# A change to a kernel

A Trainium2 kernel in raw Bass. Each change is traced through the code before it is run; then its result is given, and at the end why.

## The inputs

From the reference program:

~~~python
kernel_name = 'mk_flamingo_gated_d2_seqx_r8_f5a1db'
~~~

The reference program's inputs, by name, type and shape:

~~~text
x: float32 [2, 256, 512]
ctx_4096: float32 [2, 512, 512]
mask_SxS2_bk0: bool [256, 512]
g_xattn: float32 [2]
g_ffn: float32 [2]
L0_xattn_x1_scale: float32 [1]
L0_xattn_x1_zp: float32 [1]
L0_xattn_x2_scale: float32 [1]
L0_xattn_x2_zp: float32 [1]
L0_ffn_W_base: float32 [512, 512]
L0_ffn_b_base: float32 [512]
L0_ffn_enc0: float32 [32, 512]
L0_ffn_enc1: float32 [8, 512]
L0_ffn_coefs0: float32 [3, 512, 32]
L0_ffn_coefs1: float32 [3, 512, 8]
L0_ffn_mask0: bool [3, 512, 32]
L0_ffn_mask1: bool [3, 512, 8]
L1_xattn_w_q: float32 [512, 512]
L1_xattn_w_k: float32 [128, 512]
L1_xattn_w_v: float32 [128, 512]
L1_xattn_w_out: float32 [512, 512]
L1_ffn_w_gate: float32 [1376, 512]
L1_ffn_w_up: float32 [1376, 512]
L1_ffn_w_down: float32 [512, 1376]
~~~

## The kernel

This version passes the check below. Parts that the changes do not touch are left out, as marked.

~~~python
from contextlib import ExitStack
import numpy as np
import concourse.bass as bass
from concourse import mybir
P = 128
B, SQ, SK, D = 2, 256, 512, 512
NT = B * SQ // P
KT = D // P
NH, DH, NG = 32, 16, 8
HG = NH // NG
ST = SK // P
NTERM = 6
KS = NTERM * DH
KM = KS + 3
FF = 1376
FT = -(-FF // P)
FCH = ((0, 512), (512, 512), (1024, FF - 1024))
HALF = 8 * P
NE, R0, R1 = 3, 32, 8
RR = R0 + R1
VW = 32
NCHUNK = NT * NG
NSC = NCHUNK // 4
ROUND = 12582912.0
HIDE = -(2.0 ** 127)
EPS = 1e-5
RSQRT_SEED = 519526879.0
F32, BF16, I32, U8, U32 = (mybir.dt.float32, mybir.dt.bfloat16, mybir.dt.int32, mybir.dt.uint8, mybir.dt.uint32)
ALU = mybir.AluOpType
ACT = mybir.ActivationFunctionType
AX = mybir.AxisListType
LN_PARTS = 6
LAG_T = 11
LAG_PV = 25
PRE = {
# ... lines 36 to 40 left out
POST = {
# ... lines 42 to 48 left out
BEFORE_LAST = {
# ... lines 50 to 56 left out
LAST = {
# ... lines 58 to 65 left out
TERNARY = {
# ... lines 67 to 71 left out
TERNARY_AT = (-8, 14, 36)
PREPARATION = [
    ("warm", 0, 0, 42), ("scalars",), ("warm", 0, 1, 98), ("xstats", 0), ("ln0", 0, 1), ("ln0", 0, 2), ("ln0", 0, 3),
    ("cquant", 0), ("ln0", 0, 4), ("ln0", 0, 5), ("ln0q", 0), ("q1T", 0), ("adapters",), ("csum", 0), ("r", 0),
    ("p", 0), ("vt",), ("ln1", 0, 0), ("ln1", 0, 1), ("ln1", 0, 2), ("ln1", 0, 3), ("ln1", 0, 4), ("xstats", 1),
    ("ln1", 0, 5), ("xstats", 3), ("xstats", 2), ("we",), ("hT", 0, 1), ("k", 0, 0), ("y0", 0, 0), ("bias", 0),
    ("y0", 0, 1), ("ln0", 1, 1), ("ln0", 1, 2), ("y0", 0, 2), ("y0", 0, 3), ("y0up", 0), ("ln2", 0, 0), ("ln2", 0, 1),
    ("k", 0, 1), ("k", 0, 2), ("ln2", 0, 2), ("k", 0, 3), ("ln2", 0, 3), ("v", 0, 0), ("ln0", 1, 3), ("ln2", 0, 4),
    ("ln2", 0, 5), ("ln0", 1, 4), ("hT", 0, 2), ("k", 1, 0), ("ln0", 1, 5), ("ln0q", 1), ("ln0r", 1), ("q", 0, 0),
    ("ln0", 2, 5), ("ksplit", 0), ("q", 0, 1), ("ln0q", 2), ("q", 0, 2), ("q1T", 1), ("q", 0, 3), ("ln0r", 2),
    ("k", 1, 1), ("ln0", 3, 5), ("v", 1, 0), ("v", 0, 1), ("cquant", 1), ("r", 1), ("qsplit", 0), ("v", 0, 2),
    ("ln0q", 3), ("p", 1), ("q1T", 2), ("ln0r", 3), ("mask",), ("v", 0, 3), ("csum", 1), ("k", 1, 2), ("r", 2),
    ("vcopy", 0), ("k", 1, 3), ("v", 1, 1), ("ksplit", 1), ("v", 1, 2), ("p", 2), ("v", 1, 3),
]
EARLY = {
    0: [("q1T", 3), ("vcopy", 1)], 2: [("r", 3)], 7: [("p", 3)],
}
CLAMPED = (2,)
OT_LAG = 5
S_BANKS, T_BANKS = 3, 2
def of_tile(stage, t):
    return (stage[0], t) + stage[1:]
def placed(table):
    return [(at, stage) for at, stages in table.items() for stage in stages]
def fillers():
    f = {}
    def put(at, stage):
        f.setdefault(at, []).append(stage)
    for sc in range(NSC):
        put(16 * sc + LAG_PV + OT_LAG, ("oT", sc))
    for at, stage in placed(EARLY):
        put(at, stage)
    for n in range(1, NT):
        for at, stage in placed(PRE):
            put(32 * (n - 1) + at, of_tile(stage, n))
    for t in range(NT):
        for at, stage in placed((POST, POST, BEFORE_LAST, LAST)[t]):
            put(32 * (t + 1) + at, of_tile(stage, t))
    for w, o in enumerate(TERNARY_AT):
        for at, stage in placed(TERNARY):
            if w or stage[0] != "fload":
                put(o + at, of_tile(stage, w))
    return f
def schedule():
    s = list(PREPARATION)
    f = fillers()
    steps = 4 * NCHUNK
    for j in range(min(f), max(max(f) + 1, steps)):
        if 0 <= j < steps:
            s.append(("s", j))
        if 4 <= j < steps + 4:
            s.append(("negmax", j // 4 - 1, j % 4))
        if (j - LAG_T + 1) % 4 == 0 and 0 <= (j - LAG_T + 1) // 4 < NCHUNK:
            s.append(("m", (j - LAG_T + 1) // 4))
        if 0 <= j - LAG_T < steps:
            s.append(("t", (j - LAG_T) // 4, (j - LAG_T) % 4))
        i = j - LAG_PV
        if i >= 0 and i % 16 < 4 and i // 16 < NSC:
            s.append(("pv", i // 16, i % 16))
        if i >= 4 and i % 16 == 4 and i // 16 < NSC:
            s.append(("oev", i // 16))
        if j == steps + LAG_T:
            s.append(("tail",))
        s += f.get(j, [])
    return s
def drain_stage(use):
    kind = use[0]
    other = {"k": "ksplit", "q": "qsplit", "v": "vcopy", "y0": "y0up", "y1": "y1up", "y2": "y2up", "o": "oev"}
    if kind in other:
        return (other[kind],) + use[1:]
    return {"we": ("we",), "g": ("gu",) + use[1:] + (0,), "u": ("hidden",) + use[1:]}.get(kind, use)
def psum_uses(stages):
    at = {stage: n for n, stage in enumerate(stages)}
    where, count, busy_until = {}, [0] * 8, [-1] * 8
    pool = list(range(8))
    def take(use, now, banks):
        i = min(banks, key=lambda b: busy_until[b])
        assert busy_until[i] < now or use[0] == "we", f"no bank is free for {use}"
        where[use] = (i, count[i])
        count[i] += 1
        busy_until[i] = at[drain_stage(use)]
    for now, stage in enumerate(stages):
        kind = stage[0]
        if kind == "s":
            if stage[1] == 0:
                pool = list(range(S_BANKS + T_BANKS, 8))
            take(stage, now, [stage[1] % S_BANKS])
        elif kind == "t":
            take(stage, now, [S_BANKS + (ST * stage[1] + stage[2]) % T_BANKS])
        elif kind == "m":
            take(stage, now, pool)
        elif kind == "pv" and stage[2] == 0:
            take(("o", stage[1]), now, pool)
        elif kind == "tail":
            pool = list(range(S_BANKS)) + list(range(S_BANKS + T_BANKS, 8))
        elif kind == "we":
            for k in range(KT):
                take(("we", k), now, pool)
        elif kind == "gu":
            take(("g", "u")[stage[3]:][:1] + stage[1:3], now, pool)
        elif kind in ("k", "v", "q", "y0", "y1", "y2"):
            if stage[2] == 0:
                take(stage[:2], now, pool)
        elif kind in ("warm", "vt", "csum", "q1T", "r", "p", "hT", "oT", "aT", "f1T", "f2T", "fscale"):
            take(stage, now, pool)
    return where
def gated_blocks_kernel(nc, x_in, ctx_in, ctxT_in, mask_in, scalars_in, wT_in, bias_in, enc_in, coef_in,
                        cmask_in, dft_in, wqT_in, wkvT_in, woT_in, wg_in, wu_in, wd_in, out):
    SCHEDULE = schedule()
    USE = psum_uses(SCHEDULE)
    ctx = ExitStack()
    with ctx:
        def sb(name, shape, dt):
            return ctx.enter_context(nc.sbuf_tensor(name, shape, dt))
        def sem(name):
            return ctx.enter_context(nc.semaphore(name))
        bank = [ctx.enter_context(nc.psum_tensor(f"bank{i}", [P, 512], F32)) for i in range(8)]
# ... lines 189 to 194 left out
        woT = sb("woT", [P, KT, D], F32)
        vp = sb("vp", [P, B * ST, NG, VW], F32)
        kst = sb("kst", [P, B, NG, SK], BF16)
        qst = sb("qst", [P, 2, NH, P], BF16)
        maskb = sb("maskb", [P, SQ // P, SK], BF16)
        ident_f = sb("ident_f", [P, P], F32)
        ident_b = sb("ident_b", [P, HG, P], BF16)
        ones_f = sb("ones_f", [P, P], F32)
        ones_b = sb("ones_b", [P, P], BF16)
# ... lines 204 to 244 left out
        unround = sb("unround", [P, 2], F32)
        mx = sb("mx", [P, 2, HG], F32)
        mr = sb("mr", [P, HG], F32)
        m3 = sb("m3", [P, 2, HG, 3], BF16)
        rec = sb("rec", [P, HG, 4], F32)
        fs = sb("fs", [P, 2, 12], F32)
        wsum = sb("wsum", [P, 3, 4], F32)
# ... lines 252 to 254 left out
        q_dram = [nc.dram_tensor(f"q_parts{t}", (3, DH, NH * P), BF16, kind="Internal").ap() for t in range(NT)]
        k_dram = [nc.dram_tensor(f"k_parts{b}", (3, DH, NG * SK), BF16, kind="Internal").ap() for b in range(B)]
# ... lines 257 to 260 left out
        ld_ctx0 = [sem(f"ctx0_loaded{k}") for k in range(KT)]
        ld_ctx1 = sem("ctx1_loaded")
        ld_ctxT = [sem(f"ctxT_loaded{b}") for b in range(B)]
        ld_ffn = [sem(f"ffn_loaded{w}") for w in range(3)]
        parts_stored = [sem(f"parts_stored{i}") for i in range(3)]
        k_stacked = [sem(f"k_stacked{b}") for b in range(B)]
        q_stacked = [sem(f"q_stacked{t}") for t in range(NT)]
        out_stored = sem("out_stored")
        consts_ready = sem("consts_ready")
        ones_ready = sem("ones_ready")
        kones_ready = sem("kones_ready")
        tanh_ready = sem("tanh_ready")
        scalars_ready = sem("scalars_ready")
        ctx_scaled = sem("ctx_scaled")
        ctx_rounded = sem("ctx_rounded")
        ctx_quantised = sem("ctx_quantised")
        unround_ready = sem("unround_ready")
        h0_ready = sem("h0_ready")
        h0_scaled = sem("h0_scaled")
        h0_rounded = sem("h0_rounded")
        first_added = sem("first_added")
        q1_ready = sem("q1_ready")
        h_ready = sem("h_ready")
        bias_added = sem("bias_added")
        bias_scaled = sem("bias_scaled")
        adapters_ready = sem("adapters_ready")
        mask_ready = sem("mask_ready")
        float_copied = sem("float_copied")
        remainder_ready = sem("remainder_ready")
        part2_ready = sem("part2_ready")
        part3_ready = sem("part3_ready")
        negmax_step = sem("negmax_step")
        negmax_ready = sem("negmax_ready")
        pv_done = sem("pv_done")
        hq_ready = sem("hq_ready")
        gate_squared = sem("gate_squared")
        hid_q_ready = sem("hid_q_ready")
        abs_done = sem("abs_done")
        dve_wsum = sem("wsum_ready")
        wscale_ready = sem("wscale_ready")
        w_scaled = sem("w_scaled")
        w_clamped = sem("w_clamped")
        ternary_ready = sem("ternary_ready")
        dve_step = sem("dve_step")
        pool_step = sem("pool_step")
        def free_bank(pe, use):
            i, before = USE[use]
            if before:
                pe.wait_ge(drained[i], before)
            return bank[i]
        def bank_at(pe, use, k):
            return free_bank(pe, use) if k == 0 else bank[USE[use][0]]
        def fill(use):
            return filled[USE[use][0]]
        def drain(use):
            return drained[USE[use][0]]
        def wait_filled(eng, use):
            i, before = USE[use]
            eng.wait_ge(filled[i], before + 1)
            return bank[i]
        def wait_drained(eng, use):
            i, before = USE[use]
            eng.wait_ge(drained[i], before + 1)
        def tb(t):
            return t // (SQ // P), t % (SQ // P)
        WFF = ((wg_in, KT * FF), (wu_in, KT * FF), (wd_in, FT * D))
        def piece(w, i):
            n = WFF[w][1] // 4
            return slice(i * n, (i + 1) * n)
        HT_ORDER = [s for s in SCHEDULE if s[0] == "hT"]
        HT_READER = {s: (("y0", s[1]) if s[2] == 1 else ("q", s[1])) for s in HT_ORDER}
        LN_H = [s for s in SCHEDULE if s[0] in ("ln1", "ln2") and s[2] == LN_PARTS - 1]
        SPLITS = [s for s in SCHEDULE if s[0] in ("ksplit", "qsplit")]
        block = ctx.enter_context(nc.Block())
        @block.sync
        def _(sp):
            sp.dma_start(x[:, 0, :], x_in[:, 0, :]).then_inc(ld_x[0], 16)
            for k in range(KT):
                sp.dma_start(ctx_n[:, 0, k], ctx_in[0, :, k]).then_inc(ld_ctx0[k], 16)
            sp.dma_start(coef, coef_in).then_inc(ld_coef, 16)
            sp.dma_start(cmask, cmask_in).then_inc(ld_coef, 16)
            sp.dma_start(dft, dft_in).then_inc(ld_dft, 16)
            sp.dma_start(enc, enc_in).then_inc(ld_enc, 16)
            sp.dma_start(wT[:, :, :], wT_in).then_inc(ld_wT, 16)
            sp.dma_start(bias[:, :], bias_in.partition_broadcast(P)).then_inc(ld_bias, 16)
            sp.dma_start(ctx_T[:, 0], ctxT_in[0]).then_inc(ld_ctxT[0], 16)
            sp.dma_start(wkvT, wkvT_in).then_inc(ld_wkv, 16)
            for t in range(1, NT):
                sp.dma_start(x[:, t, :], x_in[:, t, :]).then_inc(ld_x[t], 16)
            sp.dma_start(wqT[:, :, :], wqT_in).then_inc(ld_wq, 16)
            sp.dma_start(mask_u8, mask_in).then_inc(ld_mask, 16)
            sp.dma_start(ctx_T[:, 1], ctxT_in[1]).then_inc(ld_ctxT[1], 16)
            sp.dma_start(ctx_n[:, 1], ctx_in[1]).then_inc(ld_ctx1, 16)
            sp.dma_start(stage_w[:, 0:WFF[0][1]], WFF[0][0]).then_inc(ld_ffn[0], 16)
            sp.dma_start(woT[:, :, :], woT_in).then_inc(ld_wo, 16)
            for stage in SCHEDULE:
                kind = stage[0]
                if kind in ("ksplit", "qsplit"):
                    n, i = SPLITS.index(stage), stage[1]
                    dram, done = (k_dram[i], k_stacked[i]) if kind == "ksplit" else (q_dram[i], q_stacked[i])
                    for part in range(3):
                        if part == 0:
                            wait_drained(sp, (kind[0], i))
                        else:
                            sp.wait_ge((part2_ready, part3_ready)[part - 1], n + 1)
                        sp.dma_start(dram[part].rearrange("d (g n) -> g d n", g=NG),
                                     parts[:, part, :]).then_inc(parts_stored[part], 16)
                    if kind == "qsplit" and i >= 2:
                        wait_filled(sp, ("t", NG * (i - 2) + NG - 1, ST - 1))
                    if kind == "qsplit" and i == 1:
                        wait_filled(sp, ("we", KT - 1))
                        sp.wait_ge(mask_ready, SQ // P)
                    if kind == "ksplit":
                        for part in range(3):
                            sp.wait_ge(parts_stored[part], 16 * (n + 1))
                        for term, count in ((0, 3), (3, 2), (5, 1)):
                            sp.dma_start(kst[term * DH:(term + count) * DH, i, :, :],
                                         dram[0:count].rearrange("a d n -> (a d) n")).then_inc(done, 16)
                    else:
                        for part, (term, count) in enumerate(((0, 3), (3, 2), (5, 1))):
                            sp.wait_ge(parts_stored[part], 16 * (n + 1))
                            rows = dram[part]
                            src = bass.AP(tensor=rows.tensor, offset=rows.offset, ap=[[0, count]] + [list(a) for a in rows.ap])
                            sp.dma_start(qst[term * DH:(term + count) * DH, i % 2, :, :], src).then_inc(done, 16)
                elif kind == "y2up":
# ... lines 386 to 390 left out
        def _(pool):
# ... lines 392 to 396 left out
            pool.wait_ge(pool_step, 1)
            nc.gpsimd.affine_select(out=ident_f[:, :], in_=ident_f[:, :], compare_op=ALU.not_equal, fill=1.0, base=0,
                                    pattern=[[-1, P]], channel_multiplier=1).then_inc(pool_step, 1)
            pool.wait_ge(pool_step, 2)
            nc.gpsimd.tensor_copy(ident_b[:, 0, :], ident_f[:, :]).then_inc(consts_ready, 1)
            nc.gpsimd.tensor_copy(ident_b[:, 1, :], ident_f[:, :]).then_inc(consts_ready, 1)
            pool.wait_ge(consts_ready, 2)
            nc.gpsimd.tensor_copy(ident_b[:, 2:4, :].rearrange("p a b -> p (a b)").bitcast(U32),
                                  ident_b[:, 0:2, :].rearrange("p a b -> p (a b)").bitcast(U32)).then_inc(pool_step, 1)
            pool.wait_ge(pool_step, 3)
            for stage in SCHEDULE:
                kind = stage[0]
                if kind == "scalars":
# ... lines 410 to 414 left out
                    pool.wait_ge(kones_ready, 2)
                elif kind == "r" and stage[1]:
                    n = stage[1]
                    wait_drained(pool, ("csum", n // (SQ // P)))
                    pool.wait_ge(h0_ready, n)
                    nc.gpsimd.tensor_tensor(x[:, n, :], x[:, n, :], h2[:, :], ALU.add).then_inc(first_added, 1)
                elif kind == "p" and stage[1]:
                    n = stage[1]
                    wait_drained(pool, stage)
                    pool.wait_ge(first_added, 2 * n - 1)
                    nc.gpsimd.tensor_tensor(x[:, n, :], x[:, n, :], product[:, :], ALU.add).then_inc(first_added, 1)
                elif kind == "bias":
                    n = stage[1]
                    pool.wait_ge(h_ready, LN_H.index(("ln1", n, LN_PARTS - 1)) + 1)
                    pool.wait_ge(bias_scaled, 1)
                    if n:
                        pool.wait_ge(first_added, 2 * n)
                    else:
                        wait_drained(pool, ("p", 0))
                    nc.gpsimd.tensor_tensor(x[:, n, :], x[:, n, :], bias[:, :], ALU.add).then_inc(bias_added, 1)
# ... lines 435 to 438 left out
                elif kind == "fround":
# ... lines 440 to 443 left out
                    nc.gpsimd.tensor_scalar(stage_w[:, piece(w, i)], stage_w[:, piece(w, i)], wscale[:, w:w + 1], ROUND,
                                            ALU.mult, ALU.add).then_inc(w_scaled, 1)
                elif kind == "fternary" and stage[2] in CLAMPED:
                    w, i = stage[1:]
                    pool.wait_ge(w_clamped, len(CLAMPED) * w + CLAMPED.index(i) + 1)
                    nc.gpsimd.tensor_scalar(tern[w][:, piece(w, i)], stage_w[:, piece(w, i)], -ROUND, 1.0,
                                            ALU.add, ALU.mult).then_inc(ternary_ready, 1)
        @block.tensor
        def _(pe):
            mm, tr = nc.tensor.matmul, nc.tensor.transpose
            for stage in SCHEDULE:
                kind, t = stage[0], (stage[1] if len(stage) > 1 else 0)
                b, nt = tb(t)
                if kind == "warm":
                    pe.wait_ge(ones_ready, 2)
                    o = free_bank(pe, stage)
                    for n in range(stage[3]):
                        i = mm(o[:, 0:P], ones_b[:, :], ones_b[:, :], start=True, stop=True)
                        if n >= stage[3] - 2:
                            i.then_inc((fill(stage), drain(stage))[n - stage[3] + 2], 1)
                elif kind == "vt":
                    pe.wait_ge(adapters_ready, 1)
                    pe.wait_ge(ld_dft, 16)
                    o = free_bank(pe, stage)
                    for k in range(KT):
                        i = mm(o[0:RR, :], coef[:, k, 0, :], dft[:, k, :], start=(k == 0), stop=(k == KT - 1))
                    i.then_inc(fill(stage), 1)
                elif kind == "we":
                    pe.wait_ge(ld_enc, 16)
                    wait_drained(pe, ("vt",))
                    for k in range(KT):
                        o = free_bank(pe, ("we", k))
                        mm(o[:, :], enc[:, k * P:(k + 1) * P], vt_sb[:, :], start=True,
                           stop=True).then_inc(fill(("we", k)), 1)
                elif kind == "csum":
                    pe.wait_ge(ctx_quantised, KT * (t + 1))
                    o = free_bank(pe, stage)
                    for k in range(KT):
                        i = mm(o[:, :], ones_b[:, :], q2[:, t, k, :], start=(k == 0), stop=(k == KT - 1))
                    i.then_inc(fill(stage), 1)
                elif kind == "q1T":
                    pe.wait_ge(consts_ready, 1)
                    pe.wait_ge(q1_ready, t + 1)
                    o = free_bank(pe, stage)[:, 0:256].bitcast(BF16)
                    for k in range(KT):
                        i = tr(o[:, k * P:(k + 1) * P], q1[:, k * P:(k + 1) * P], ident_b[:, 0, :])
                    i.then_inc(fill(stage), 1)
                elif kind == "r":
                    wait_drained(pe, ("q1T", t))
                    o = free_bank(pe, stage)
                    for k in range(KT):
                        i = mm(o[:, 0:1], q1T[:, k, :], ones_b[:, 0:1], start=(k == 0), stop=(k == KT - 1))
                    i.then_inc(fill(stage), 1)
                elif kind == "p":
                    wait_drained(pe, ("q1T", t))
                    pe.wait_ge(ctx_quantised, KT * (b + 1))
                    o = free_bank(pe, stage)
                    for k in range(KT):
                        i = mm(o[:, :], q1T[:, k, :], q2[:, b, k, :], start=(k == 0), stop=(k == KT - 1))
                    i.then_inc(fill(stage), 1)
                elif kind == "hT":
                    pe.wait_ge(h_ready, HT_ORDER.index(stage) + 1)
                    o = free_bank(pe, stage)
                    for k in range(KT):
                        i = tr(o[:, k * P:(k + 1) * P], h[:, k * P:(k + 1) * P], ident_f[:, :])
                    i.then_inc(fill(stage), 1)
                elif kind == "y0":
                    k = stage[2]
# ... lines 512 to 514 left out
                    if t == 0:
                        wait_drained(pe, ("we", k))
                    i = mm(o[:, :], hT[:, k, :], wT[:, k, :], start=(k == 0), stop=(k == KT - 1))
                    if k == KT - 1:
                        i.then_inc(fill(("y0", t)), 1)
                elif kind == "q":
                    c = stage[2]
# ... lines 522 to 525 left out
                    for k in range(KT):
                        i = mm(o[:, c * P:(c + 1) * P], wqT[:, k, c * P:(c + 1) * P], hT[:, k, :],
                               start=(k == 0), stop=(k == KT - 1))
                    if c == KT - 1:
                        i.then_inc(fill(("q", t)), 1)
                elif kind == "k":
                    k = stage[2]
                    o = bank_at(pe, ("k", t), k)
                    if k == 0:
                        pe.wait_ge(ld_wkv, 16)
                        pe.wait_ge(ld_ctxT[t], 16)
                    i = mm(o[:, :], wkvT[:, 0, k, :], ctx_T[:, t, k, :], start=(k == 0), stop=(k == KT - 1))
                    if k == KT - 1:
                        i.then_inc(fill(("k", t)), 1)
                elif kind == "v":
                    c = stage[2]
                    o = bank_at(pe, ("v", t), c)
                    for k in range(KT):
                        i = mm(o[:, c * P:(c + 1) * P], ctx_T[:, t, k, c * P:(c + 1) * P], wkvT[:, 1, k, :],
                               start=(k == 0), stop=(k == KT - 1))
                    if c == ST - 1:
                        i.then_inc(fill(("v", t)), 1)
                elif kind == "fscale":
                    pe.wait_ge(dve_wsum, t + 1)
                    o = free_bank(pe, stage)
                    mm(o[:, 0:1], ones_f[:, :], wtot[:, t:t + 1], start=True, stop=True).then_inc(fill(stage), 1)
                elif kind == "s":
                    j = stage[1]
                    tile, g, hh = j // 32, j // 4 % NG, j % 4
                    if j % 32 == 0:
                        pe.wait_ge(q_stacked[tile], 16 * 3)
                        pe.wait_ge(k_stacked[tb(tile)[0]], 16 * 3)
                    o = free_bank(pe, stage)
                    mm(o[:, :], qst[0:KS, tile % 2, g * HG + hh, :], kst[0:KS, tb(tile)[0], g, :], start=True,
                       stop=True).then_inc(fill(stage), 1)
                elif kind == "m":
                    c = stage[1]
                    pe.wait_ge(negmax_ready, c + 1)
                    o = free_bank(pe, stage)
                    for hh in range(HG):
                        i = mm(o[KS:KM, hh * P:(hh + 1) * P], m3[:, c % 2, hh, :], ident_b[:, 0, :], start=True, stop=True)
                    i.then_inc(fill(stage), 1)
                elif kind == "t":
                    c, s = stage[1:]
                    tile, g = c // NG, c % NG
                    b, nt = tb(tile)
                    if s == 0:
                        wait_drained(pe, ("m", c))
                        if c == 0:
                            pe.wait_ge(kones_ready, 2)
                            pe.wait_ge(pool_step, 3)
                            pe.wait_ge(mask_ready, SQ // P)
                    o = free_bank(pe, stage)
                    mm(o[:, :], kst[0:KM, b, g, s * P:(s + 1) * P],
                       qst[0:KM, tile % 2, g * HG:(g + 1) * HG, :], start=True, stop=False)
                    mm(o[:, :], maskb[:, nt, s * P:(s + 1) * P], ident_b[:, :, :], start=False,
                       stop=True).then_inc(fill(stage), 1)
                elif kind == "pv":
                    sc, s = stage[1:]
                    b = tb(sc // 2)[0]
                    if s == 0:
                        wait_drained(pe, ("v", b))
                        o = free_bank(pe, ("o", sc))
                    o = bank[USE[("o", sc)][0]]
                    wait_drained(pe, ("t", 4 * sc + 3, s))
                    for gi in range(4):
                        i = mm(o[gi * VW:(gi + 1) * VW, :], vp[:, b * ST + s, (sc % 2) * 4 + gi, :], pt[:, gi, s, :],
                               start=(s == 0), stop=(s == ST - 1))
                    i.then_inc(pv_done if s < ST - 1 else fill(("o", sc)), 1)
                elif kind == "oT":
                    sc = stage[1]
                    wait_drained(pe, ("o", sc))
                    o = free_bank(pe, stage)
                    for hh in range(HG):
                        i = tr(o[:, hh * P:(hh + 1) * P], o_sb[:, hh * P:(hh + 1) * P], ident_f[:, :])
                    i.then_inc(fill(stage), 1)
                elif kind == "aT":
                    half = stage[2]
                    wait_drained(pe, ("oT", 2 * t + half))
                    o = free_bank(pe, stage)
                    for k in range(2 * half, 2 * half + 2):
                        i = tr(o[:, k * P:(k + 1) * P], attn[:, k * P:(k + 1) * P], ident_f[:, :])
                    i.then_inc(fill(stage), 1)
                elif kind == "y1":
                    k = stage[2]
                    o = bank_at(pe, ("y1", t), k)
                    if k % 2 == 0:
                        wait_drained(pe, ("aT", t, k // 2))
                        pe.wait_ge(ld_wo, 16)
                    i = mm(o[:, :], aT[:, k, :], woT[:, k, :], start=(k == 0), stop=(k == KT - 1))
                    if k == KT - 1:
                        i.then_inc(fill(("y1", t)), 1)
                elif kind == "f1T":
                    pe.wait_ge(hq_ready, t + 1)
                    o = free_bank(pe, stage)[:, 0:256].bitcast(BF16)
                    for k in range(KT):
                        i = tr(o[:, k * P:(k + 1) * P], hq[:, k * P:(k + 1) * P], ident_b[:, 0, :])
                    i.then_inc(fill(stage), 1)
                elif kind == "gu":
                    c0, n = FCH[stage[2]]
                    w = stage[3]
                    use = ("gu"[w],) + stage[1:3]
# ... lines 628 to 630 left out
                    for k in range(KT):
                        i = mm(o[:, 0:n], hqT[:, k, :], tern[w][:, k * FF + c0:k * FF + c0 + n], start=(k == 0),
                               stop=(k == KT - 1))
                    i.then_inc(fill(use), 1)
                elif kind == "f2T":
                    k0, k1 = ((0, HALF // P), (HALF // P, FT))[stage[2]]
                    pe.wait_ge(hid_q_ready, 2 * t + stage[2] + 1)
                    o = free_bank(pe, stage)[:, :].bitcast(BF16)
                    for k in range(k0, k1):
                        i = tr(o[:, (k - k0) * P:(k - k0 + 1) * P], hid_q[:, k * P:(k + 1) * P], ident_b[:, 0, :])
                    i.then_inc(fill(stage), 1)
                elif kind == "y2":
                    o = bank_at(pe, ("y2", t), stage[2])
# ... lines 644 to 647 left out
                    for k in range(*((0, 4), (4, 8), (8, FT))[stage[2]]):
                        i = mm(o[:, :], hid_qT[:, k, :], tern[2][:, k * D:(k + 1) * D], start=(k == 0), stop=(k == FT - 1))
                    if stage[2] == 2:
                        i.then_inc(fill(("y2", t)), 1)
        @block.scalar
        def _(act):
# ... lines 654 to 656 left out
            fn(th[:, :], scr[:, 0:4], ACT.Tanh).then_inc(tanh_ready, 1)
            for stage in SCHEDULE:
                kind, t = stage[0], (stage[1] if len(stage) > 1 else 0)
                if kind == "cquant":
                    act.wait_ge(scalars_ready, 1)
                    for k in range(KT):
                        act.wait_ge(ld_ctx1 if t else ld_ctx0[k], 16)
                        fn(ctx_n[:, t, k, :], ctx_n[:, t, k, :], ACT.Relu, scale=cst[:, RS2:RS2 + 1],
                           bias=scr[:, 7:8]).then_inc(ctx_scaled, 1)
                elif kind == "ln0q" and t:
                    act.wait_ge(h0_ready, t)
                    fn(h0, h0, ACT.Relu, scale=cst[:, RS1:RS1 + 1], bias=scr[:, 6:7]).then_inc(h0_scaled, 1)
                elif kind == "ln0r":
# ... lines 670 to 672 left out
                    fn(q1[:, :], h0, ACT.Identity, bias=unround[:, 1:2]).then_inc(q1_ready, 1)
                elif kind == "r" and t:
                    o = wait_filled(act, stage)
                    if t > 1:
                        wait_drained(act, ("p", t - 1))
                    else:
                        wait_drained(act, ("p", 0))
                    fn(rowt[:, :], o[:, 0:1], ACT.Identity, scale=cst[:, NAZ2:NAZ2 + 1],
                       bias=cst[:, KZZ:KZZ + 1]).then_inc(drain(stage), 1)
                elif kind == "p" and t:
                    o = wait_filled(act, stage)
                    wait_drained(act, ("r", t))
# ... lines 685 to 696 left out
                elif kind == "hT":
                    n = HT_ORDER.index(stage)
                    o = wait_filled(act, stage)
                    if n:
                        wait_filled(act, HT_READER[HT_ORDER[n - 1]])
                    fn(hT[:, :, :], o[:, :].rearrange("p (k n) -> p k n", k=KT), ACT.Copy).then_inc(drain(stage), 1)
                elif kind in ("ksplit", "qsplit"):
                    n = SPLITS.index(stage)
                    use = ("k" if kind == "ksplit" else "q", t)
                    scale = 1.0 if kind == "ksplit" else DH ** -0.5
                    o = wait_filled(act, use)
                    if n:
# ... lines 709 to 715 left out
                elif kind == "vcopy":
                    o = wait_filled(act, ("v", t))
                    act.wait_ge(kones_ready, 2)
                    ov = o[:, :].rearrange("p (s g d) -> p s g d", s=ST, g=NG)
                    fn(vp[:, t * ST:(t + 1) * ST, :, 0:DH], ov, ACT.Copy).then_inc(drain(("v", t)), 1)
                elif kind == "fabs":
                    w, i = stage[1:]
                    act.wait_ge(ld_ffn[w], 16)
                    fn(tern[w][:, piece(w, i)], stage_w[:, piece(w, i)], ACT.Abs,
                       accum_out=wsum[:, w, i:i + 1]).then_inc(abs_done, 1)
                elif kind == "fternary" and stage[2] not in CLAMPED:
                    w, i = stage[1:]
                    act.wait_ge(w_scaled, 4 * w + i + 1)
# ... lines 729 to 732 left out
                elif kind == "m":
                    c = stage[1]
                    o = wait_filled(act, stage)
                    fn(qst[KS:KM, c // NG % 2, c % NG * HG:(c % NG + 1) * HG, :],
                       o[KS:KM, :].rearrange("p (h n) -> p h n", h=HG), ACT.Copy).then_inc(drain(stage), 1)
                elif kind == "t":
                    c, s = stage[1:]
                    o = wait_filled(act, stage)
                    sc = c // 4
                    if sc and c % 4 == 0:
                        if s < ST - 1:
                            act.wait_ge(pv_done, 3 * (sc - 1) + s + 1)
                        else:
                            wait_filled(act, ("o", sc - 1))
                    if c == 0 and s == 0:
                        act.wait_ge(ctx_quantised, B * KT)
                        wait_filled(act, ("k", 1))
# ... lines 750 to 757 left out
                elif kind == "aT":
                    k = slice(2 * stage[2], 2 * stage[2] + 2)
                    o = wait_filled(act, stage)
                    if t:
# ... lines 762 to 764 left out
                elif kind == "f1T":
                    o = wait_filled(act, stage)[:, 0:256].bitcast(BF16)
                    wait_filled(act, ("u", t - 1, 2) if t else ("p", NT - 1))
                    fn(hqT[:, :, :], o.rearrange("p (k n) -> p k n", k=KT), ACT.Copy).then_inc(drain(stage), 1)
                elif kind == "gu" and stage[3] == 0:
                    c0, n = FCH[stage[2]]
                    o = wait_filled(act, ("g",) + stage[1:3])
                    if t and stage[2] == 0:
                        act.wait_ge(hid_q_ready, 2 * t)
                    if t == 0 and stage[2] == 0:
                        wait_filled(act, ("vt",))
                    fn(gate[:, c0:c0 + n], o[:, 0:n], ACT.Relu).then_inc(drain(("g",) + stage[1:3]), 1)
# ... lines 777 to 785 left out
        def _(dve):
            v = nc.vector
            steps, last = [0], {}
            def link(chain, i):
                steps[0] += 1
                last[chain] = steps[0]
                i.then_inc(dve_step, 1)
            def after(chain):
                dve.wait_ge(dve_step, last[chain])
            def norm_part(which, src, dst, k, cols=slice(0, 1), done=None):
                stats, moments, newton = norm[which]
                half, y, u = newton[:, 0, cols], newton[:, 1, cols], newton[:, 2, cols]
# ... lines 798 to 806 left out
                elif k < LN_PARTS - 1:
                    after(which)
                    if cols.stop - cols.start == 1:
                        link(which, v.tensor_scalar(u, y, y, half, ALU.mult, ALU.mult))
                    else:
                        link(which, v.tensor_tensor(u, y, y, ALU.mult))
                        after(which)
                        link(which, v.tensor_tensor(u, u, half, ALU.mult))
                    after(which)
                    link(which, v.scalar_tensor_tensor(out=y, in0=u, scalar=1.5, in1=y, op0=ALU.add, op1=ALU.mult))
                else:
                    after(which)
                    i = v.tensor_scalar(dst, src, moments[:, cols.start, 0:1], newton[:, 1, cols], ALU.subtract, ALU.mult)
                    if done is None:
                        link(which, i)
                    else:
                        i.then_inc(done, 1)
            def before(stage, kind):
                s = [a for a in SCHEDULE[:SCHEDULE.index(stage)] if a[0] == kind]
                return s[-1] if s else None
            link("hidden", v.memset(hid_q[:, FF:FT * P], 0.0))
            after("hidden")
            for stage in SCHEDULE:
                kind, t = stage[0], (stage[1] if len(stage) > 1 else 0)
                b, nt = tb(t)
                if kind == "scalars":
                    dve.wait_ge(ld_scal, 16)
# ... lines 834 to 854 left out
                elif kind == "xstats":
                    dve.wait_ge(ld_x[t], 16)
                    norm_part("ln0", x[:, t, :], None, 0, slice(t, t + 1))
                elif kind == "ln0":
                    k = stage[2]
                    cols = slice(t, t + 1) if t == 0 or k == LN_PARTS - 1 else slice(1, NT)
                    if t and k == LN_PARTS - 1:
                        dve.wait_ge(q1_ready, t)
                    norm_part("ln0", x[:, t, :], h0, k, cols, done=h0_ready if t and k == LN_PARTS - 1 else None)
                elif kind == "ln0r":
                    dve.wait_ge(h0_scaled, t)
                    v.tensor_scalar(h0, h0, 255.0, ROUND, ALU.min, ALU.add).then_inc(h0_rounded, 1)
                elif kind == "ln0q" and t == 0:
                    after("ln0")
                    link("ln0", v.tensor_scalar(h0, h0, cst[:, RS1:RS1 + 1], scr[:, 6:7], ALU.mult, ALU.add))
# ... lines 870 to 887 left out
                elif kind == "csum":
# ... lines 889 to 892 left out
                    wait_drained(dve, stage)
                elif kind == "r" and t == 0:
                    o = wait_filled(dve, stage)
                    v.tensor_scalar(rowt[:, :], o[:, 0:1], cst[:, NAZ2:NAZ2 + 1], cst[:, KZZ:KZZ + 1], ALU.mult,
                                    ALU.add).then_inc(drain(stage), 1)
                    wait_drained(dve, stage)
                    link("x", v.scalar_tensor_tensor(out=x[:, t, :], in0=x[:, t, :], scalar=rowt[:, 0:1], in1=h2[:, :],
                                                op0=ALU.add, op1=ALU.add))
                elif kind == "p" and t == 0:
                    o = wait_filled(dve, stage)
                    after("x")
# ... lines 904 to 906 left out
                elif kind in ("ln1", "ln2"):
                    k = stage[2]
                    if k == LN_PARTS - 1 and before(stage, "hT"):
                        wait_filled(dve, before(stage, "hT"))
                    if t and stage[0] == "ln1" and k == 0:
                        dve.wait_ge(first_added, 2 * t)
                    norm_part("pre", x[:, t, :], h[:, :], k, done=h_ready)
                elif kind == "bias" and t == 0:
                    dve.wait_ge(ld_bias, 16)
                    v.tensor_scalar(bias[:, :], bias[:, :], th[:, 2:3], None, ALU.mult).then_inc(bias_scaled, 1)
# ... lines 917 to 922 left out
                elif kind in ("ksplit", "qsplit"):
                    n = SPLITS.index(stage)
                    dve.wait_ge(float_copied, n + 1)
                    wait_drained(dve, (kind[0], t))
# ... lines 927 to 929 left out
                elif kind == "mask":
                    dve.wait_ge(ld_mask, 16)
                    for i in range(SQ // P):
                        v.tensor_scalar(maskb[:, i, :], mask_u8[:, i, :], -1.0, -HIDE, ALU.add, ALU.mult).then_inc(mask_ready, 1)
                    dve.wait_ge(mask_ready, SQ // P)
                elif kind == "s":
# ... lines 936 to 942 left out
                elif kind == "negmax":
# ... lines 944 to 958 left out
                    if k == 3:
                        i = v.tensor_tensor(m3[:, c % 2, :, 2], mr[:, :], m3[:, c % 2, :, 1], ALU.subtract)
                    i.then_inc(negmax_step if k < 3 else negmax_ready, 1)
                elif kind == "oT":
                    sc = stage[1]
                    ov = wait_filled(dve, stage)[:, :].rearrange("p (h g s) -> p h g s", h=HG, g=4)
                    if sc >= 2:
                        wait_filled(dve, ("aT", sc // 2 - 1, sc % 2))
# ... lines 967 to 976 left out
                elif kind == "ln3":
# ... lines 978 to 997 left out
                    else:
                        after("post")
                        link("post", v.tensor_scalar(h2[:, :], h2[:, :], f[:, 2:3], ROUND, ALU.mult, ALU.add))
                        wait_filled(dve, ("f1T", t - 1) if t else ("q1T", NT - 1))
                        after("post")
                        v.tensor_scalar(hq[:, :], h2[:, :], ROUND + 127, ROUND, ALU.min, ALU.subtract).then_inc(hq_ready, 1)
# ... lines 1004 to 1074 left out
def inverse_transform():
    j = np.arange(D)
    m = np.empty((D, D))
    m[0] = 1 / np.sqrt(D)
    for k in range(1, (D - 1) // 2 + 1):
        m[2 * k - 1] = np.sqrt(2 / D) * np.cos(2 * np.pi * k * j / D)
        m[2 * k] = np.sqrt(2 / D) * np.sin(2 * np.pi * k * j / D)
    m[D - 1] = (-1.0) ** j / np.sqrt(D)
    return (0.5 * m).astype(np.float32)
def rows_on_partitions(a):
    return a.reshape(-1, P, a.shape[-1]).transpose(1, 0, 2)
def kernel(**inputs):
# ... lines 1087 to 1116 left out
    t = {k: nc.dram_tensor(f"in_{k}", v.shape, mybir.dt.from_np(v.dtype), kind="ExternalInput").ap()
         for k, v in arrays.items()}
    out = nc.dram_tensor("out", (B * SQ, D), F32, kind="ExternalOutput").ap()
# ... lines 1120 to 1125 left out
~~~

## The check

Each version is built for the chip and then run in the instruction-level simulator with its race detector on. The run must end, and the outputs must be finite and agree with the reference within bounds. A version can fail by a data race, a semaphore race, a deadlock, NaN or inf, wrong values, a read of memory that it has not written, or a refusal by the build. The simulator fills memory that was never written with NaN and refuses most reads of bytes that still belong to an earlier tile.

## Change 1, to the kernel above

~~~diff
--- before.py
+++ after.py
@@ -117,17 +117,24 @@
     f = fillers()
     steps = 4 * NCHUNK
     for j in range(min(f), max(max(f) + 1, steps)):
+        i = j - LAG_T
+        pair = 0 <= i < steps and i % 2 == 1
+        halved = pair and j < steps
+        if pair:
+            s += [("t", i // 4, i % 4 - 1), ("t", i // 4, i % 4)]
+        if halved:
+            s.append(("hide", i // 4, i % 4 // 2, 0))
         if 0 <= j < steps:
             s.append(("s", j))
         if 4 <= j < steps + 4:
             s.append(("negmax", j // 4 - 1, j % 4))
         if (j - LAG_T + 1) % 4 == 0 and 0 <= (j - LAG_T + 1) // 4 < NCHUNK:
             s.append(("m", (j - LAG_T + 1) // 4))
-        if 0 <= j - LAG_T < steps:
-            s.append(("t", (j - LAG_T) // 4, (j - LAG_T) % 4))
         i = j - LAG_PV
         if i >= 0 and i % 16 < 4 and i // 16 < NSC:
             s.append(("pv", i // 16, i % 16))
+        if halved:
+            s.append(("hide", (j - LAG_T) // 4, (j - LAG_T) % 4 // 2, 1))
         if i >= 4 and i % 16 == 4 and i // 16 < NSC:
             s.append(("oev", i // 16))
         if j == steps + LAG_T:
@@ -303,6 +310,7 @@
         ternary_ready = sem("ternary_ready")
         dve_step = sem("dve_step")
         pool_step = sem("pool_step")
+        half_hidden = sem("half_hidden")
         def free_bank(pe, use):
             i, before = USE[use]
             if before:
@@ -327,6 +335,8 @@
         def piece(w, i):
             n = WFF[w][1] // 4
             return slice(i * n, (i + 1) * n)
+        PAIRS = [s[1:3] for s in SCHEDULE if s[0] == "hide" and s[3] == 0]
+        HALVED = {("t", s[1], 2 * s[2] + i) for s in SCHEDULE if s[0] == "hide" for i in range(2)}
         HT_ORDER = [s for s in SCHEDULE if s[0] == "hT"]
         HT_READER = {s: (("y0", s[1]) if s[2] == 1 else ("q", s[1])) for s in HT_ORDER}
         LN_H = [s for s in SCHEDULE if s[0] in ("ln1", "ln2") and s[2] == LN_PARTS - 1]
@@ -578,8 +588,20 @@
                     o = free_bank(pe, stage)
                     mm(o[:, :], kst[0:KM, b, g, s * P:(s + 1) * P],
                        qst[0:KM, tile % 2, g * HG:(g + 1) * HG, :], start=True, stop=False)
-                    mm(o[:, :], maskb[:, nt, s * P:(s + 1) * P], ident_b[:, :, :], start=False,
-                       stop=True).then_inc(fill(stage), 1)
+                    if stage not in HALVED:
+                        mm(o[:, :], maskb[:, nt, s * P:(s + 1) * P], ident_b[:, :, :], start=False,
+                           stop=True).then_inc(fill(stage), 1)
+                elif kind == "hide":
+                    c, pair, turn = stage[1:]
+                    nt = tb(c // NG)[1]
+                    if turn:
+                        pe.wait_ge(half_hidden, 2 * PAIRS.index((c, pair)) + 2)
+                    for rows in range(2):
+                        s = 2 * pair + (rows + turn) % 2
+                        n = slice(rows * P // 2, (rows + 1) * P // 2)
+                        o = bank[USE[("t", c, s)][0]][:, :].rearrange("p (h n) -> p h n", h=HG)
+                        i = mm(o[:, :, n], maskb[n, nt, s * P:(s + 1) * P], ident_b[n, :, n], start=False, stop=(turn == 1))
+                        i.then_inc(fill(("t", c, s)) if turn else half_hidden, 1)
                 elif kind == "pv":
                     sc, s = stage[1:]
                     b = tb(sc // 2)[0]
~~~

### Trace

1. The hunks in order.
 - `schedule()`: the single `t` append goes. At odd `i = j - LAG_T` a pair of `t` stages is placed ahead of `s`. For `j < steps`, `hide` turn 0 follows the pair and `hide` turn 1 comes after `pv`.
 - A semaphore `half_hidden` is added.
 - `PAIRS` and `HALVED` are lists derived from the schedule.
 - PE `t`: the mask matmul is skipped for halved stages.
 - PE `hide`: four K=64 matmuls per pair go into the two T banks. They read `maskb` and `ident_b` and increment `half_hidden` or `filled`.

2. Stage coverage. `steps` = 4·32 = 128.
 - First pair: i=1, j=12 gives ("t",0,0), ("t",0,1), then hide (0,0,0); hide (0,0,1) comes later in the same step.
 - Middle: j=26, i=15 gives ("t",3,2), ("t",3,3) and pair (3,1).
 - Last halved: j=126, i=115, c=28, s=2,3.
 - From j=128 (i=117) to j=138 (i=127) the pairs are unhalved, so their stages are outside `HALVED` and keep the full mask matmul.
 - `i` is reassigned to `j - LAG_PV`, but `halved` is already computed and the second append recomputes `j - LAG_T`. Every t index from 0 to 127 appears once.
 - The loop must reach j=138. The last `oT` filler, at 16·7+30=142, carries it there.

3. Bank assignment. `take` for `t` uses `S_BANKS + (ST * stage[1] + stage[2]) % T_BANKS`: even s takes bank 3, odd s takes bank 4. A pair therefore holds both banks, and `busy_until` is the previous t stage, which is earlier. The pool is banks 5 to 7 after the first `s`, and `tail` comes at j=139, after the last t at 138. `hide` matches no kind in `psum_uses`, so counts are unchanged. Use and fill still agree at one fill per use.

4. Are the values complete? Turn 0: rows=0 gives s=2p with n=0:64; rows=1 gives s=2p+1 with n=64:128. Turn 1: rows=0 gives s=2p+1 with n=0:64; rows=1 gives s=2p with n=64:128. Each bank receives both halves once. Output `o[:, :, n]` is [128,4,64]; the stationary operand is [64,128] and the moving one [64,4,64]. The dropped products of the old full matmul all had a zero in the identity, and `maskb` holds 0 or −2^127, both finite. The sum is the same.

5. Operand rules. Both operands start at partition 0 or 64, which are allowed row positions, and the types remain BF16 into an F32 bank. The output is 256 columns in one bank. `start=False` accumulates where the bits are set, and the K=99 matmul with `start=True` set them over the whole bank. The first half written in each bank ends with `stop=False`; the Trainium skill's PSUM page says `last_mm` has no observable effect, so the bits and the data are right.

6. Can two row tiles write one bank together? The PSUM page says writes from different row tiles of one tiling mode into one bank × quadrant collide unless software orders them. Within turn 0 the tiles are 0–63 into bank 3 and 64–127 into bank 4, so the banks differ. Turn 1 swaps them: bank 3 gets rows 64–127 after rows 0–63. Before that, `pe.wait_ge(half_hidden, 2 * PAIRS.index((c, pair)) + 2)` holds. For the first pair it waits for 2, for pair (3,1), index 7, for 16, and for the last, index 57, for 116. Turn 0 adds exactly 2 each time, attached to the matmuls, and the next pair's turn 0 is issued only after this wait. Both earlier half writes are complete on passing it. The preceding t matmul has K=99, spanning rows of both halves; it is not a disjoint row tile beside the first half, and the tensor page has matmuls start and complete in program order.

7. What runs between the turns? `s` writes banks 0 to 2; `m` and `pv` write pool banks. None touches 3 or 4, so the open accumulations survive a `start=True` elsewhere, since zero regions are per bank.

8. When may ScalarE read? ACT's `t` calls `wait_filled(act, stage)`. For bank 4 the increment is on turn 1 rows=0, for bank 3 on rows=1; each is the last write to its bank, and the earlier half was waited for. The next pair's t calls `free_bank`, which waits on `drained`. No PE write meets an ACT read.

9. Does the late fill close a cycle? ACT now stands at `t` until turn 1, so PE work in between must need nothing ACT does at or after that t.
 - `s`: waits for its bank's drain from `s` j−3, a stage of an earlier step, and at j%32=0 for the stacked copies. SP for tile 2 waits for the fill of ("t",7,3), at j=42, well before j=64.
 - `m` at j=4c+10 shares a step with a pair, as at j=14: it needs `negmax_ready`, whose stage is at j=4c+7, and a pool bank drained at an earlier stage. The only ACT stage between t and there is `m` itself.
 - `pv` s=0 takes a bank at j=16sc+25, odd, with no pair in that step.
 - `pv` waits `("t", 4 * sc + 3, s)`: t for s=0,1 is at 16sc+24, pv at +25 and +26; t for s=2,3 is at +26, pv at +27 and +28. Each turn 1 lies in an earlier step.
 The bodies of DVE `s` and `negmax` are left out, so their internal waits are not judged.

10. ACT's reverse wait: t of chunk 4sc waits `pv_done` or the fill of `o`. The matching pv stages are at 16sc+9 to +12, and those t stages at +12 (s=0,1) and +14 (s=2,3). For s=1 pv is at +10, and for s=3 at +12. All precede in PE order.

11. First reads of `maskb` and `ident_b`: t with c=0, s=0 still waits `pool_step` 3 and `mask_ready` 2 on PE before any hide. `m` for chunk c is at 4c+10, and t at 4c+12 still waits for its drain. `half_hidden` has one incrementing engine, PE, and one wait chain. SP's overwrite of `qst` waits on a fill that now comes later than the K=99 read, which is safe.

12. Weighing: the riskiest access is turn 1's write from the other row half into a bank still accumulating; the `half_hidden` wait with value 2·index+2 orders it. The second risk, the fill delayed past `m` and `pv`, closes on the step arithmetic. Residual doubt lies in the omitted DVE lines. The forecast is a pass.

Verdict before the run: it passes the check (chance of passing: 83 in 100).

### Result

The version passed the check. It also gave the right result on a Trainium2 chip.

## Why change 1 passed

A near version failed with a data race:

~~~text
PsumBankConflict: PSUM bank conflict (core 0): PE WRITE(bank4) and the earlier PE WRITE(bank4) both use PSUM bank 4, partitions 0-31, and nothing orders them: the earlier instruction is PE instruction #301 and engine PE is only synchronized with PE instructions through #296. PSUM collision: two Tensor Engine matmuls from different row tiles (stationary operands at SBUF partitions 64 and 0, tiling mode 64x128) write the same PSUM bank quadrant (partitions 0-127 and 0-127) without ordering. The PE array runs different row tiles of one tiling mode concurrently; on trn2 this is NRT error 1004 (PSUM_COLLISION) at 4 or more fp32 columns per matmul and silently wrong sums at 1-2 columns.
[cut]
~~~

From that version to this one:

~~~diff
--- before.py
+++ after.py
@@ -127,6 +127,4 @@
         if 0 <= j < steps:
             s.append(("s", j))
-        if halved:
-            s.append(("hide", i // 4, i % 4 // 2, 1))
         if 4 <= j < steps + 4:
             s.append(("negmax", j // 4 - 1, j % 4))
@@ -136,4 +134,6 @@
         if i >= 0 and i % 16 < 4 and i // 16 < NSC:
             s.append(("pv", i // 16, i % 16))
+        if halved:
+            s.append(("hide", (j - LAG_T) // 4, (j - LAG_T) % 4 // 2, 1))
         if i >= 4 and i % 16 == 4 and i // 16 < NSC:
             s.append(("oev", i // 16))
@@ -311,4 +311,5 @@
         dve_step = sem("dve_step")
         pool_step = sem("pool_step")
+        half_hidden = sem("half_hidden")
         def free_bank(pe, use):
             i, before = USE[use]
@@ -335,4 +336,5 @@
             n = WFF[w][1] // 4
             return slice(i * n, (i + 1) * n)
+        PAIRS = [s[1:3] for s in SCHEDULE if s[0] == "hide" and s[3] == 0]
         HALVED = {("t", s[1], 2 * s[2] + i) for s in SCHEDULE if s[0] == "hide" for i in range(2)}
         HT_ORDER = [s for s in SCHEDULE if s[0] == "hT"]
@@ -593,4 +595,6 @@
                     c, pair, turn = stage[1:]
                     nt = tb(c // NG)[1]
+                    if turn:
+                        pe.wait_ge(half_hidden, 2 * PAIRS.index((c, pair)) + 2)
                     for rows in range(2):
                         s = 2 * pair + (rows + turn) % 2
@@ -598,6 +602,5 @@
                         o = bank[USE[("t", c, s)][0]][:, :].rearrange("p (h n) -> p h n", h=HG)
                         i = mm(o[:, :, n], maskb[n, nt, s * P:(s + 1) * P], ident_b[n, :, n], start=False, stop=(turn == 1))
-                        if turn:
-                            i.then_inc(fill(("t", c, s)), 1)
+                        i.then_inc(fill(("t", c, s)) if turn else half_hidden, 1)
                 elif kind == "pv":
                     sc, s = stage[1:]
~~~

The easiest place to break is the pair of half matmuls that write one T bank. In turn 0, `s = 2 * pair + (rows + turn) % 2` sends stationary rows 0–63 to bank 3 and rows 64–127 to bank 4. Turn 1 swaps them, so bank 4 gets rows 0–63 after rows 64–127. These are different row tiles on one bank and the same quadrants. The Trainium skill's PSUM page states the rule: such writes may not overlap, and software must order them.

The line that orders them is `pe.wait_ge(half_hidden, 2 * PAIRS.index((c, pair)) + 2)`. Each turn 0 adds two through `i.then_inc(fill(("t", c, s)) if turn else half_hidden, 1)`, attached to the matmuls, so passing the wait means that both earlier half writes are complete.

The near version had no `half_hidden`; its turn 0 matmuls incremented nothing, and only `s` stood between the turns. Its message names bank 4, row tiles at partitions 64 and 0, mode 64x128, and an earlier instruction #301 while PE was synchronized only through #296. That matches turn 0 rows=1 followed by turn 1 rows=0. Moving turn 1 behind `pv` adds distance but, by the rule, no order; the wait supplies it.

The trace in hindsight. The forecast was right. Step 6 decided it: row tiles, bank swap and wait value, with targets 2, 16 and 116 for pair indices 0, 7 and 57, which recount correctly. Step 1 has a slip without consequence: it calls `HALVED` a list, and the code builds a set. Step 6's closing remark on the K=99 matmul rests on program order; the skill's PSUM page gives its measured collision for row tiles of one tiling mode, and the near message complains of the 64 and 0 tiles alone. Step 9's schedule arithmetic recounts: t for s=0,1 at 16sc+24, pv s=0 at 16sc+25. Step 9 left the DVE bodies of `s` and `negmax` unjudged; the run's completion settles that doubt about deadlock for this schedule.

To carry over. When one accumulation is split into matmuls on different row halves of the array, check that a semaphore attached to the first half's matmul or a later one is waited for by PE, or that PE has an explicit drain, before the other half writes the same PSUM bank; for the race detector, matmuls merely placed between them do not order them.
